# A change to a kernel

A Trainium2 kernel in Tile for eight cores. Each change is traced through the code before it is run; then its result is given, and at the end why.

## The inputs

From the reference program:

~~~python
kernel_name = 'mk_decoder_postln_d1_seqx_r4_af434f'
~~~

The reference program's inputs, by name, type and shape, before any split over the cores:

~~~text
x: bfloat16 [8, 256, 512]
ctx_512: bfloat16 [8, 256, 128]
L0_attn_w_in: bfloat16 [2048, 512]
L0_attn_w_out: bfloat16 [512, 1024]
L0_attn_conv_w: bfloat16 [1024, 1, 4]
L0_attn_conv_b: bfloat16 [1024]
L0_attn_D: bfloat16 [1024]
L0_xattn_Wq: bfloat16 [512, 512]
L0_xattn_Wkv_expand: bfloat16 [1024, 128]
L0_xattn_Wout: bfloat16 [512, 512]
L0_ffn_W_router: bfloat16 [512, 8]
L0_ffn_We_gate: bfloat16 [8, 512, 352]
L0_ffn_We_up: bfloat16 [8, 512, 352]
L0_ffn_We_down: bfloat16 [8, 352, 512]
L0_ffn_Ws_gate: bfloat16 [512, 704]
L0_ffn_Ws_up: bfloat16 [512, 704]
L0_ffn_Ws_down: bfloat16 [704, 512]
~~~

## The kernel

This version passes the check below.

~~~python
import concourse.bass as bass
import concourse.tile as tile
from concourse import mybir
from concourse.masks import make_identity
from concourse.libnrt import PhysicalAddress
from concourse.replica_groups import get_dma_mask_from_physical, logical_to_physical_core_id
BF = mybir.dt.bfloat16
F32 = mybir.dt.float32
ACT = mybir.ActivationFunctionType
ALU = mybir.AluOpType
AX = mybir.AxisListType
NEG = -1.0e30
CAP = 64
def input_shard_spec():
    b = ("core_a", "core_b", "hbm")
    h, ab = "hbm", ("core_a", "core_b")
    return {"x": (b, None, None), "ctx_512": (b, None, None), "L0_attn_w_out": (None, b), "L0_attn_D": (b,),
            "L0_xattn_Wq": (h, ab), "L0_xattn_Wout": (h, ab), "L0_xattn_Wkv_expand": (b, None)}
def weave(*gens):
    live = list(gens)
    while live:
        for g in list(live):
            try:
                next(g)
                yield
            except StopIteration:
                live.remove(g)
def drain(*gens):
    for g in gens:
        for _ in g:
            pass
def kernel(tc, ins, outs):
    nc = tc.nc
    out = outs[0]
    V, S, G, T, D = nc.vector, nc.scalar, nc.gpsimd, nc.tensor, nc.sync
    with tc.sbuf_pool(name="w", bufs=1) as wp, tc.sbuf_pool(name="a", bufs=1) as ap_, \
            tc.sbuf_pool(name="r", bufs=4) as rp, tc.psum_pool(name="ps", bufs=8) as pp:
        def ps(shape, dtype=F32):
            return pp.tile(shape, dtype, name="ps", tag="ps")
        flip = [0]
        def evac(o, i):
            flip[0] ^= 1
            if flip[0]:
                V.tensor_copy(o, i)
            else:
                S.copy(o, i)
        ident = wp.tile([128, 128], BF, name="ident")
        make_identity(nc, ident[:])
        x_sb = ap_.tile([128, 2, 512], BF, name="x_sb")
        D.dma_start(out=x_sb[:], in_=ins["x"][0].rearrange("(t p) c -> p t c", p=128))
        wo_s = wp.tile([128, 4, 128], BF, name="wo_s")
        D.dma_start(out=wo_s[:], in_=ins["L0_attn_w_out"].rearrange("(k p) d -> p k d", p=128))
        wq_s = wp.tile([128, 2, 128], BF, name="wq_s")
        S.dma_start(out=wq_s[:], in_=ins["L0_xattn_Wq"].rearrange("(k p) d -> p k d", p=128))
        wx_s = wp.tile([128, 2, 128], BF, name="wx_s")
        S.dma_start(out=wx_s[:], in_=ins["L0_xattn_Wout"].rearrange("(k p) d -> p k d", p=128))
        wkv_s = wp.tile([128, 128], BF, name="wkv_s")
        S.dma_start(out=wkv_s[:], in_=ins["L0_xattn_Wkv_expand"][:, :])
        dd = wp.tile([128, 1], BF, name="dd")
        G.dma_start(out=dd[:], in_=ins["L0_attn_D"].rearrange("(p k) -> p k", k=1), allow_slow_non_contiguous=True)
        win_n = wp.tile([128, 16, 512], BF, name="win_n", tag="A")
        win_src = ins["L0_attn_w_in"].rearrange("(k p) c -> p k c", p=128)
        for i in range(8):
            (S if i % 2 else D).dma_start(out=win_n[:, 2 * i:2 * i + 2, :], in_=win_src[:, 2 * i:2 * i + 2, :])
        cwr = wp.tile([8, 4 * 128], BF, name="cwr")
        G.dma_start(out=cwr[:], in_=ins["L0_attn_conv_w"].rearrange("(k p) o j -> k (p o j)", p=128))
        cbr = wp.tile([8, 128], BF, name="cbr")
        G.dma_start(out=cbr[:], in_=ins["L0_attn_conv_b"].rearrange("(k p) -> k p", p=128))
        ctx_sb = ap_.tile([128, 2, 128], BF, name="ctx_sb")
        D.dma_start(out=ctx_sb[:], in_=ins["ctx_512"][0].rearrange("(t p) c -> p t c", p=128))
        wr = wp.tile([128, 4, 8], BF, name="wr")
        D.dma_start(out=wr[:], in_=ins["L0_ffn_W_router"].rearrange("(k p) e -> p k e", p=128))
        wsg = wp.tile([128, 4, 704], BF, name="wsg")
        D.dma_start(out=wsg[:], in_=ins["L0_ffn_Ws_gate"].rearrange("(k p) h -> p k h", p=128))
        wsu = wp.tile([128, 4, 704], BF, name="wsu")
        D.dma_start(out=wsu[:], in_=ins["L0_ffn_Ws_up"].rearrange("(k p) h -> p k h", p=128))
        wsd = wp.tile([128, 6, 512], BF, name="wsd")
        V.memset(wsd[0:64, 5, :], 0.0)
        D.dma_start(out=wsd[:, 0:5, :], in_=ins["L0_ffn_Ws_down"][0:640, :].rearrange("(k p) h -> p k h", p=128))
        D.dma_start(out=wsd[64:128, 5, :], in_=ins["L0_ffn_Ws_down"][640:704, :])
        weg = wp.tile([128, 4, 2816], BF, name="weg")
        weu = wp.tile([128, 4, 2816], BF, name="weu")
        wed = wp.tile([128, 8, 3, 512], BF, name="wed", tag="A")
        wed_src = ins["L0_ffn_We_down"]
        for e in range(8):
            D.dma_start(out=weg[:, :, 352 * e:352 * e + 352], in_=ins["L0_ffn_We_gate"][e].rearrange("(k p) h -> p k h", p=128))
            D.dma_start(out=weu[:, :, 352 * e:352 * e + 352], in_=ins["L0_ffn_We_up"][e].rearrange("(k p) h -> p k h", p=128))
        for i in range(2):
            es = slice(4 * i, 4 * i + 4)
            for c in range(2):
                D.dma_start(out=wed[:, es, c, :], in_=wed_src[es, 128 * c:128 * c + 128, :].rearrange("e p c -> p e c"))
            D.dma_start(out=wed[32:128, es, 2, :], in_=wed_src[es, 256:352, :].rearrange("e p c -> p e c"))
        mask = wp.tile([128, 4, 128], BF, name="mask")
        G.memset(mask[:], 0.0)
        G.affine_select(out=mask[:], in_=mask[:], compare_op=ALU.is_ge, fill=NEG, base=0, pattern=[[0, 4], [-1, 128]], channel_multiplier=1)
        tri = wp.tile([128, 128], BF, name="tri")
        G.memset(tri[:], 1.0)
        G.affine_select(out=tri[:], in_=tri[:], compare_op=ALU.is_ge, fill=0.0, base=0, pattern=[[1, 128]], channel_multiplier=-1)
        iota_f = wp.tile([128, CAP], F32, name="iota_f")
        G.iota(iota_f[:], pattern=[[1, CAP]], base=1, channel_multiplier=0, allow_small_or_imprecise_dtypes=True)
        iota = wp.tile([128, CAP], BF, name="iota")
        V.tensor_copy(iota[:], iota_f[:])
        sel4 = wp.tile([128, 4, 128], BF, name="sel4")
        V.tensor_copy(sel4[:, :, :], ident[:, 0:4].unsqueeze(2).broadcast_to([128, 4, 128]))
        for r in range(1, 4):
            V.tensor_copy(sel4[32 * r:32 * r + 32, :, :], ident[32 * r:32 * r + 32, 32 * r:32 * r + 4].unsqueeze(2).broadcast_to([32, 4, 128]))
        mhalf = wp.tile([128, 1], F32, name="mhalf")
        V.memset(mhalf[:], -0.5)
        mine = wp.tile([128, 1152], BF, name="mine")
        every = wp.tile([128, 8, 1152], BF, name="every")
        xT = wp.tile([128, 4, 256], BF, name="xT", tag="XT")
        p = ps([128, 4, 256], BF)
        for t in range(2):
            for c in range(4):
                T.transpose(p[:, c, 128 * t:128 * t + 128], x_sb[:, t, 128 * c:128 * c + 128], ident[:])
        V.tensor_copy(xT[:, 0:2], p[:, 0:2])
        S.copy(xT[:, 2:4], p[:, 2:4])
        p = ps([128, 8, 128], BF)
        p2 = ps([128, 128], BF)
        for c in range(4):
            T.transpose(p[:, c, :], wo_s[:, c, :], ident[:])
        for c in range(2):
            T.transpose(p[:, 4 + c, :], wq_s[:, c, :], ident[:])
            T.transpose(p[:, 6 + c, :], wx_s[:, c, :], ident[:])
        T.transpose(p2[:], wkv_s[:], ident[:])
        V.tensor_scalar(mine[:, 0:512], p[:, 0:4, :].rearrange("p a b -> p (a b)"), dd[:], None, op0=ALU.mult)
        S.copy(mine[:, 512:1024], p[:, 4:8, :].rearrange("p a b -> p (a b)"))
        V.tensor_copy(mine[:, 1024:1152], p2[:])
        with tc.collective(replica_groups=[list(range(8))], shared_outs=[every[:]], sems=1) as cc:
            cc.remote_dma_broadcast_einops(every[:], mine[:], remote_sem=cc.sems[0], repeat="R p f -> S p R f")
            cc.wait_inc(cc.sems[0], 16, acquire=[every[:]])
        cw = wp.tile([128, 5, 8], F32, name="cw")
        p = ps([128, 5, 8], BF)
        for j in range(4):
            T.transpose(p[:, j, :], cwr[:].rearrange("k (p j) -> k p j", j=4)[:, :, j], ident[0:8, 0:8])
        T.transpose(p[:, 4, :], cbr[:], ident[0:8, 0:8])
        V.tensor_copy(cw[:], p[:])
        diag = wp.tile([128, 8, 4, 128], BF, name="diag", tag="DG")
        def mkdiag(dt):
            for k in range(4):
                (V if k < 2 else G).tensor_scalar(diag[:, dt, k, :], ident[:], cw[:, k, dt:dt + 1], None, op0=ALU.mult)
        winT = wp.tile([128, 4, 2048], BF, name="winT", tag="B")
        xi = wp.tile([128, 8, 260], BF, name="xi", tag="XI")
        V.memset(xi[:, :, 0:4], 0.0)
        sg = wp.tile([128, 8, 256], BF, name="sg", tag="SG")
        hT = ap_.tile([128, 8, 256], BF, name="hT")
        def win_T(i):
            p = ps([128, 4, 256], BF)
            for j in range(2):
                for c in range(4):
                    T.transpose(p[:, c, 128 * j:128 * j + 128], win_n[:, 2 * i + j, 128 * c:128 * c + 128], ident[:])
            evac(winT[:, :, 256 * i:256 * i + 256], p[:])
        def inproj(i):
            p = ps([128, 2, 256])
            for j in range(2):
                o = 256 * i + 128 * j
                for c in range(4):
                    T.matmul(p[:, j, :], winT[:, c, o:o + 128], xT[:, c, :], start=(c == 0), stop=(c == 3))
            if i < 4:
                V.tensor_copy(xi[:, 2 * i:2 * i + 2, 4:260], p[:])
            else:
                S.activation(sg[:, 2 * i - 8:2 * i - 6, :], p[:], ACT.Silu)
        def conv(i):
            p = ps([128, 2, 256])
            for j in range(2):
                dt = 2 * i + j
                for k in range(4):
                    T.matmul(p[:, j, :], diag[:, dt, k, :], xi[:, dt, 1 + k:257 + k], start=(k == 0), stop=(k == 3))
            sc = rp.tile([128, 2, 256], BF, name="sc", bufs=2)
            for j in range(2):
                dt = 2 * i + j
                S.activation(sc[:, j, :], p[:, j, :], ACT.Silu, bias=cw[:, 4, dt:dt + 1])
            V.tensor_tensor(hT[:, 2 * i:2 * i + 2, :], sc[:], sg[:, 2 * i:2 * i + 2, :], op=ALU.mult)
        for i in range(8):
            win_T(i)
            mkdiag(i)
            if i:
                inproj(i - 1)
            if i >= 5:
                conv(i - 5)
        inproj(7)
        conv(3)
        ctxT = ap_.tile([128, 256], BF, name="ctxT")
        kT = ap_.tile([128, 4, 256], BF, name="kT")
        va = ap_.tile([128, 2, 16, 33], BF, name="va")
        def ctx_kv():
            p = ps([128, 2, 128], BF)
            for t in range(2):
                T.transpose(p[:, t, :], ctx_sb[:, t, :], ident[:])
            evac(ctxT[:], p[:].rearrange("p a b -> p (a b)"))
            yield
            for i in range(2):
                p = ps([128, 2, 256])
                for j in range(2):
                    T.matmul(p[:, j, :], every[:, 2 * i + j, 1024:1152], ctxT[:], start=True, stop=True)
                evac(kT[:, 2 * i:2 * i + 2, :], p[:])
            V.memset(va[:, :, :, 32:33], 1.0)
            for t in range(2):
                p = ps([128, 16, 32])
                T.matmul(p[:].rearrange("p a b -> p (a b)"), ctxT[:, 128 * t:128 * t + 128], every[:, 4:8, 1024:1152], start=True, stop=True)
                evac(va[:, t, :, 0:32], p[:])
        def ln_stats(v):
            st = rp.tile([128, 6], F32, name="st")
            V.bn_stats(st[:], v)
            mv = rp.tile([128, 2], F32, name="mv")
            V.bn_aggr(mv[:], st[:])
            rs = rp.tile([128, 1], F32, name="rs")
            V.tensor_scalar(rs[:], mv[:, 1:2], 1e-5, None, op0=ALU.add)
            G.tensor_tensor(rs[:], rs[:], mhalf[:], op=ALU.pow)
            return mv, rs
        def layernorm_split(v, hi, lo):
            mv, rs = ln_stats(v)
            V.tensor_scalar(hi, v, mv[:, 0:1], rs[:], op0=ALU.subtract, op1=ALU.mult)
            nb = rp.tile([128, 1], F32, name="nb")
            V.scalar_tensor_tensor(nb[:], mv[:, 0:1], -1.0, rs[:], op0=ALU.mult, op1=ALU.mult)
            y32 = rp.tile([128, 512], F32, name="y32", bufs=2)
            S.activation(y32[:], v, ACT.Identity, bias=nb[:], scale=rs[:])
            G.tensor_tensor(lo, y32[:], hi, op=ALU.subtract)
        def transpose_act(dst, src):
            p = ps([128, 4, 128], BF)
            for c in range(4):
                T.transpose(p[:, c, :], src[:, 128 * c:128 * c + 128], ident[:])
            evac(dst, p[:])
        x1h = ap_.tile([128, 2, 512], BF, name="x1h")
        x1l = ap_.tile([128, 2, 512], BF, name="x1l")
        x1T = ap_.tile([128, 2, 4, 128], BF, name="x1T")
        def outproj(t):
            p = ps([128, 512])
            T.matmul(p[:], ident[:], x_sb[:, t, :], start=True, stop=False)
            for k in range(8):
                T.matmul(p[:], hT[:, k, 128 * t:128 * t + 128], every[:, k, 0:512], start=False, stop=(k == 7))
            layernorm_split(p[:], x1h[:, t, :], x1l[:, t, :])
        outproj(0)
        outproj(1)
        drain(ctx_kv())
        x2h = ap_.tile([128, 2, 512], BF, name="x2h")
        x2l = ap_.tile([128, 2, 512], BF, name="x2l")
        x2T = ap_.tile([128, 2, 4, 128], BF, name="x2T")
        x2lT = wp.tile([128, 2, 4, 128], BF, name="x2lT", tag="XT")
        pT0 = wp.tile([128, 2, 16, 128], BF, name="pT0", tag="DG")
        pT1 = wp.tile([128, 16, 128], BF, name="pT1", tag="C")
        G.memset(wed[0:32, :, 2, :], 0.0)
        isd = 1.0 / (32.0 ** 0.5)
        def attention(t):
            nk = 128 * (t + 1)
            tp = 4 if t == 0 else 2
            transpose_act(x1T[:, t], x1h[:, t, :])
            yield
            qT = rp.tile([128, 4, 128], BF, name="qT", bufs=2)
            p = ps([128, 4, 128])
            for j in range(4):
                for c in range(4):
                    T.matmul(p[:, j, :], every[:, 2 * c + j // 2, 512 + 128 * (j % 2):640 + 128 * (j % 2)], x1T[:, t, c, :], start=(c == 0), stop=(c == 3))
            evac(qT[:], p[:])
            yield
            nm = rp.tile([128, 4, 32], BF, name="nm", bufs=2)
            V.memset(nm[:], 0.0)
            for t0 in range(0, 4, tp):
                banks = [ps([128, tp, nk]) for r in range(4)]
                for r in range(4):
                    T.matmul(banks[r][:, :, nk - 128:nk], ident[:], mask[:, 0:tp, :], start=True, stop=False, skip_group_check=True)
                for j in range(tp):
                    for r in range(4):
                        rr = slice(32 * r, 32 * r + 32)
                        T.matmul(banks[r][:, j, :], qT[rr, t0 + j, :], kT[rr, t0 + j, 0:nk], start=False, stop=(j == tp - 1), skip_group_check=True)
                for r in range(4):
                    V.tensor_reduce(nm[:, r, t0:t0 + tp], banks[r][:], axis=AX.X, op=ALU.max, negate=True)
                yield
            p = ps([128, 128], BF)
            T.transpose(p[:], nm[:].rearrange("p a b -> p (a b)"), ident[:])
            nmT = rp.tile([128, 128], BF, name="nmT", bufs=2)
            V.tensor_copy(nmT[:], p[:])
            pT = [pT0[:, t], pT1[:]][0:t + 1]
            for kt in range(t + 1):
                yield
                ks = slice(128 * kt, 128 * kt + 128)
                banks = [ps([128, 4, 128]) for r in range(4)]
                for j in range(4):
                    for r in range(4):
                        rr = slice(32 * r, 32 * r + 32)
                        T.matmul(banks[r][:, j, :], kT[rr, j, ks], qT[rr, j, :], start=(j == 0), stop=False, skip_group_check=True)
                for j in range(4):
                    for r in range(4):
                        rr = slice(32 * r, 32 * r + 32)
                        T.matmul(banks[r][:, j, :], sel4[rr, j, :], nmT[rr, :], start=False, stop=(j == 3), skip_group_check=True)
                for r in range(4):
                    pr = pT[kt][:, 4 * r:4 * r + 4, :]
                    S.activation(pr, banks[r][:], ACT.Exp, scale=isd)
                    if kt == t:
                        G.affine_select(out=pr, in_=pr, compare_op=ALU.is_ge, fill=0.0, base=0, pattern=[[0, 4], [1, 128]], channel_multiplier=-1)
            yield
            po = [ps([128, 8, 33]), ps([128, 8, 33])]
            for h in range(16):
                r, j = h % 4, h // 4
                for kt in range(t + 1):
                    T.matmul(po[h // 8][:, h % 8, :], pT[kt][:, 4 * r + j, :], va[:, kt, h, :], start=(kt == 0 and h % 8 == 0), stop=(kt == t), skip_group_check=True)
            o_n = rp.tile([128, 16, 32], BF, name="o_n", bufs=2)
            rc = rp.tile([128, 16], F32, name="rc")
            for i, q in enumerate(po):
                V.reciprocal(rc[:, 8 * i:8 * i + 8], q[:, :, 32])
                V.tensor_tensor(o_n[:, 8 * i:8 * i + 8, :], q[:, :, 0:32], rc[:, 8 * i:8 * i + 8].unsqueeze(2).broadcast_to([128, 8, 32]), op=ALU.mult)
            yield
            oT = rp.tile([128, 4, 128], BF, name="oT", bufs=2)
            transpose_act(oT[:], o_n[:].rearrange("p a b -> p (a b)"))
            yield
            p = ps([128, 512])
            T.matmul(p[:], ident[:], x1h[:, t, :], start=True, stop=False)
            T.matmul(p[:], ident[:], x1l[:, t, :], start=False, stop=False)
            for c in range(4):
                T.matmul(p[:], oT[:, c, :], every[:, 2 * c:2 * c + 2, 768:1024], start=False, stop=(c == 3))
            layernorm_split(p[:], x2h[:, t, :], x2l[:, t, :])
            yield
            transpose_act(x2T[:, t], x2h[:, t, :])
            yield
            transpose_act(x2lT[:, t], x2l[:, t, :])
        def router(t, st):
            p = ps([128, 8])
            for c in range(4):
                T.matmul(p[:], x2T[:, t, c, :], wr[:, c, :], start=(c == 0), stop=False)
            for c in range(4):
                T.matmul(p[:], x2lT[:, t, c, :], wr[:, c, :], start=False, stop=(c == 3))
            lg = rp.tile([128, 8], F32, name="lg")
            V.tensor_copy(lg[:], p[:])
            m8 = rp.tile([128, 8], F32, name="m8")
            V.max(m8[:], lg[:])
            mk = rp.tile([128, 8], BF, name="mk")
            V.tensor_scalar(mk[:], lg[:], m8[:, 1:2], None, op0=ALU.is_ge)
            ex = rp.tile([128, 8], F32, name="ex")
            V.tensor_scalar(ex[:], lg[:], m8[:, 0:1], None, op0=ALU.subtract)
            sm = rp.tile([128, 1], F32, name="sm")
            S.activation(ex[:], ex[:], ACT.Exp, accum_out=sm[:])
            yield
            p = ps([128, 8])
            T.matmul(p[:], tri[:], mk[:], start=True, stop=True)
            pos = rp.tile([128, 8], BF, name="pos")
            V.tensor_tensor(pos[:], p[:], mk[:], op=ALU.mult)
            P = rp.tile([128, 8, CAP], BF, name="P", bufs=2)
            V.tensor_tensor(P[:], iota[:].unsqueeze(1).broadcast_to([128, 8, CAP]), pos[:].unsqueeze(2).broadcast_to([128, 8, CAP]), op=ALU.is_equal)
            V.reciprocal(sm[:], sm[:])
            cmb = rp.tile([128, 8], BF, name="cmb")
            V.scalar_tensor_tensor(cmb[:], ex[:], sm[:], mk[:], op0=ALU.mult, op1=ALU.mult)
            Pc = rp.tile([128, 8, CAP], BF, name="Pc", bufs=2)
            G.tensor_tensor(Pc[:], P[:], cmb[:].unsqueeze(2).broadcast_to([128, 8, CAP]), op=ALU.mult)
            st["P"], st["Pc"] = P, Pc
            yield
        def silu_mul(dst, pg, pu, n):
            th = rp.tile([128, n], BF, name="th%d" % n, bufs=2)
            S.activation(th[:], pg, ACT.Tanh, scale=0.5)
            w = rp.tile([128, n], BF, name="w%d" % n, bufs=2)
            V.scalar_tensor_tensor(w[:], th[:], 1.0, pg, op0=ALU.add, op1=ALU.mult)
            V.scalar_tensor_tensor(dst, w[:], 0.5, pu, op0=ALU.mult, op1=ALU.mult)
        def shared(t, st):
            hs = hs_all[:, t]
            st["hs"] = hs
            for g in range(2):
                pg, pu = ps([128, 3, 128]), ps([128, 3, 128])
                for w, p in ((wsg, pg), (wsu, pu)):
                    for j in range(3):
                        o = min(128 * (3 * g + j), 576)
                        for c in range(4):
                            T.matmul(p[:, j, :], w[:, c, o:o + 128], x2T[:, t, c, :], start=(c == 0), stop=(c == 3))
                    yield
                silu_mul(hs[:, 3 * g:3 * g + 3, :].rearrange("p a b -> p (a b)"), pg[:].rearrange("p a b -> p (a b)"), pu[:].rearrange("p a b -> p (a b)"), 384)
        def experts(t, st):
            P, Pc = st["P"], st["Pc"]
            Xg = wp.tile([128, 4, 8 * CAP], BF, name="Xg", tag="SG")
            for c in range(4):
                p = ps([128, 8 * CAP])
                T.matmul(p[:], x2h[:, t, 128 * c:128 * c + 128], P[:].rearrange("p e s -> p (e s)"), start=True, stop=True)
                evac(Xg[:, c, :], p[:])
            yield
            PcT = rp.tile([128, 4, 128], BF, name="PcT", bufs=1)
            transpose_act(PcT[:], Pc[:].rearrange("p e s -> p (e s)"))
            hr = wp.tile([128, 8, 3, CAP], BF, name="hr", tag="Q1")
            for i in range(4):
                pg, pu = ps([128, 2, 3, CAP]), ps([128, 2, 3, CAP])
                for w, p in ((weg, pg), (weu, pu)):
                    for j in range(2):
                        e = 2 * i + j
                        for k in range(3):
                            o = 352 * e + min(128 * k, 224)
                            for c in range(4):
                                T.matmul(p[:, j, k, :], w[:, c, o:o + 128], Xg[:, c, CAP * e:CAP * e + CAP], start=(c == 0), stop=(c == 3))
                    yield
                f = "p a b c -> p (a b c)"
                silu_mul(hr[:, 2 * i:2 * i + 2].rearrange(f), pg[:].rearrange(f), pu[:].rearrange(f), 384)
            Y = wp.tile([128, 4, 512], BF, name="Y", tag="XI")
            for i in range(4):
                p = ps([128, 512])
                for k in range(3):
                    for j in range(2):
                        T.matmul(p[64 * j:64 * j + 64, :], hr[:, 2 * i + j, k, :], wed[:, 2 * i + j, k, :], start=(k == 0), stop=(k == 2), skip_group_check=True)
                evac(Y[:, i, :], p[:])
                yield
            hs = st["hs"]
            p = ps([128, 512])
            T.matmul(p[:], ident[:], x2h[:, t, :], start=True, stop=False)
            for k in range(6):
                T.matmul(p[:], hs[:, k, :], wsd[:, k, :], start=False, stop=False)
            for i in range(4):
                T.matmul(p[:], PcT[:, i, :], Y[:, i, :], start=False, stop=(i == 3))
            mv, rs = ln_stats(p[:])
            y = ap_.tile([128, 512], BF, name="y%d" % t)
            V.tensor_scalar(y[:], p[:], mv[:, 0:1], rs[:], op0=ALU.subtract, op1=ALU.mult)
            st["y"] = y
        def gather_all(t, y):
            ev = wp.tile([128, 8, 512], BF, name="ev%d" % t, tag="B")
            with tc.collective(replica_groups=[list(range(8))], shared_outs=[ev[:]], sems=1) as cc:
                cc.remote_dma_broadcast_einops(ev[:], y[:], remote_sem=cc.sems[0], repeat="R p f -> S p R f")
                cc.wait_inc(cc.sems[0], 16, acquire=[ev[:]])
            for r in range(0, 8, 4):
                (D if r else S).dma_start(out=out[r:r + 4, 128 * t:128 * t + 128, :].rearrange("r p c -> p r c"), in_=ev[:, r:r + 4, :])
        hs_all = wp.tile([128, 2, 6, 128], BF, name="hs", tag="Q2")
        s0, s1 = {}, {}
        def chain(*fs):
            for f in fs:
                yield from f() if callable(f) else f
        def lag(n):
            for _ in range(n):
                yield
        drain(weave(chain(attention(0), weave(router(0, s0), shared(0, s0)), lambda: experts(0, s0)), chain(lag(3), attention(1), router(1, s1))))
        gather_all(0, s0["y"])
        drain(shared(1, s1))
        drain(experts(1, s1))
        gather_all(1, s1["y"])
~~~

## The check

Each version is built for the chip and then run in the instruction-level simulator with its race detector on. The run must end, and the outputs must be finite and agree with the reference within bounds. A version can fail by a data race, a semaphore race, a deadlock, NaN or inf, wrong values, a read of memory that it has not written, or a refusal by the build. The simulator fills memory that was never written with NaN and refuses most reads of bytes that still belong to an earlier tile. Tile gives a tile its slot at its first write; tiles of one tag take their slots in the order in which the code first writes them, while other ready work may be reordered; a deadlock over slots is found when the kernel is built. The race detector takes semaphore waits and drains, with what follows from them, as order. Queue order serves between TensorE's matmuls and transposes, except in the row-tile case below; on another engine it does not order a compute instruction's write after an earlier compute instruction's read, whatever the distance. It also counts as data races, when nothing orders them, two engines on one PSUM bank and 32-partition quadrant, reads included; two matmuls from different row tiles of one tiling mode into one bank and quadrant; and two Pool instructions in which different Q7 cores both read or both write the same 16 partitions, the cores being counted from each operand's start partition. A wait on an engine's compute instruction covers its earlier compute instructions. Most reads of SBUF or PSUM bytes last written under another tensor's name are refused, padding included.

## Change 1, to the kernel above

~~~diff
--- before.py
+++ after.py
@@ -106,7 +106,7 @@
             V.tensor_copy(sel4[32 * r:32 * r + 32, :, :], ident[32 * r:32 * r + 32, 32 * r:32 * r + 4].unsqueeze(2).broadcast_to([32, 4, 128]))
         mhalf = wp.tile([128, 1], F32, name="mhalf")
         V.memset(mhalf[:], -0.5)
-        mine = wp.tile([128, 1152], BF, name="mine")
+        mine = wp.tile([128, 1152], BF, name="mine", tag="Q1")
         every = wp.tile([128, 8, 1152], BF, name="every")
         xT = wp.tile([128, 4, 256], BF, name="xT", tag="XT")
         p = ps([128, 4, 256], BF)
@@ -123,63 +123,75 @@
             T.transpose(p[:, 4 + c, :], wq_s[:, c, :], ident[:])
             T.transpose(p[:, 6 + c, :], wx_s[:, c, :], ident[:])
         T.transpose(p2[:], wkv_s[:], ident[:])
-        V.tensor_scalar(mine[:, 0:512], p[:, 0:4, :].rearrange("p a b -> p (a b)"), dd[:], None, op0=ALU.mult)
+        V.tensor_scalar(mine[:, 0:512], p[:, 0:4, :].rearrange("p a b -> p (a b)"), dd[:], 0.25, op0=ALU.mult, op1=ALU.mult)
         S.copy(mine[:, 512:1024], p[:, 4:8, :].rearrange("p a b -> p (a b)"))
         V.tensor_copy(mine[:, 1024:1152], p2[:])
         with tc.collective(replica_groups=[list(range(8))], shared_outs=[every[:]], sems=1) as cc:
             cc.remote_dma_broadcast_einops(every[:], mine[:], remote_sem=cc.sems[0], repeat="R p f -> S p R f")
             cc.wait_inc(cc.sems[0], 16, acquire=[every[:]])
-        cw = wp.tile([128, 5, 8], F32, name="cw")
-        p = ps([128, 5, 8], BF)
+        cw = wp.tile([128, 4, 8], F32, name="cw")
+        p = ps([128, 4, 8], BF)
         for j in range(4):
             T.transpose(p[:, j, :], cwr[:].rearrange("k (p j) -> k p j", j=4)[:, :, j], ident[0:8, 0:8])
-        T.transpose(p[:, 4, :], cbr[:], ident[0:8, 0:8])
+        selb = wp.tile([8, 8, 128], BF, name="selb", tag="Q2")
+        V.tensor_copy(selb[:], ident[0:8, 0:8].unsqueeze(2).broadcast_to([8, 8, 128]))
         V.tensor_copy(cw[:], p[:])
         diag = wp.tile([128, 8, 4, 128], BF, name="diag", tag="DG")
         def mkdiag(dt):
             for k in range(4):
                 (V if k < 2 else G).tensor_scalar(diag[:, dt, k, :], ident[:], cw[:, k, dt:dt + 1], None, op0=ALU.mult)
         winT = wp.tile([128, 4, 2048], BF, name="winT", tag="B")
-        xi = wp.tile([128, 8, 260], BF, name="xi", tag="XI")
-        V.memset(xi[:, :, 0:4], 0.0)
-        sg = wp.tile([128, 8, 256], BF, name="sg", tag="SG")
-        hT = ap_.tile([128, 8, 256], BF, name="hT")
+        xi = [wp.tile([128, 8, 132], BF, name="xi%d" % t, tag="XI%d" % t) for t in range(2)]
+        V.memset(xi[0][:, :, 0:4], 0.0)
+        hT = [ap_.tile([128, 8, 128], BF, name="hT%d" % t) for t in range(2)]
         def win_T(i):
             p = ps([128, 4, 256], BF)
             for j in range(2):
                 for c in range(4):
                     T.transpose(p[:, c, 128 * j:128 * j + 128], win_n[:, 2 * i + j, 128 * c:128 * c + 128], ident[:])
             evac(winT[:, :, 256 * i:256 * i + 256], p[:])
-        def inproj(i):
-            p = ps([128, 2, 256])
-            for j in range(2):
-                o = 256 * i + 128 * j
-                for c in range(4):
-                    T.matmul(p[:, j, :], winT[:, c, o:o + 128], xT[:, c, :], start=(c == 0), stop=(c == 3))
-            if i < 4:
-                V.tensor_copy(xi[:, 2 * i:2 * i + 2, 4:260], p[:])
-            else:
-                S.activation(sg[:, 2 * i - 8:2 * i - 6, :], p[:], ACT.Silu)
-        def conv(i):
-            p = ps([128, 2, 256])
-            for j in range(2):
-                dt = 2 * i + j
-                for k in range(4):
-                    T.matmul(p[:, j, :], diag[:, dt, k, :], xi[:, dt, 1 + k:257 + k], start=(k == 0), stop=(k == 3))
-            sc = rp.tile([128, 2, 256], BF, name="sc", bufs=2)
-            for j in range(2):
-                dt = 2 * i + j
-                S.activation(sc[:, j, :], p[:, j, :], ACT.Silu, bias=cw[:, 4, dt:dt + 1])
-            V.tensor_tensor(hT[:, 2 * i:2 * i + 2, :], sc[:], sg[:, 2 * i:2 * i + 2, :], op=ALU.mult)
-        for i in range(8):
-            win_T(i)
-            mkdiag(i)
-            if i:
-                inproj(i - 1)
-            if i >= 5:
-                conv(i - 5)
-        inproj(7)
-        conv(3)
+        def glu1(z):
+            th = rp.tile([128, 512], F32, name="th", tag="th", bufs=2)
+            S.activation(th[:], z, ACT.Tanh, scale=0.5)
+            w = rp.tile([128, 512], BF, name="w", tag="w", bufs=4)
+            V.scalar_tensor_tensor(w[:], th[:], 1.0, z, op0=ALU.add, op1=ALU.mult)
+            return w
+        def mixer(t):
+            ts_ = slice(128 * t, 128 * t + 128)
+            sg = []
+            for g in (0, 1, 2, 3):
+                p = ps([128, 4, 128])
+                for j in range(4):
+                    if t == 0 and j % 2 == 0:
+                        win_T(2 * g + j // 2)
+                        mkdiag(2 * g + j // 2)
+                        yield
+                for j in range(4):
+                    o = 512 * g + 128 * j
+                    for c in range(4):
+                        T.matmul(p[:, j, :], winT[:, c, o:o + 128], xT[:, c, ts_], start=(c == 0), stop=(c == 3))
+                if g < 2:
+                    evac(xi[t][:, 4 * g:4 * g + 4, 4:132], p[:])
+                    if t == 0:
+                        G.tensor_copy(xi[1][:, 4 * g:4 * g + 4, 0:4], xi[0][:, 4 * g:4 * g + 4, 128:132])
+                else:
+                    sg.append(glu1(p[:].rearrange("p a b -> p (a b)")))
+                yield
+            for g in range(2):
+                p = ps([128, 4, 128])
+                T.matmul(p[:], cbr[:], selb[:, 4 * g:4 * g + 4, :], start=True, stop=False, skip_group_check=True)
+                for j in range(4):
+                    for k in range(4):
+                        T.matmul(p[:, j, :], diag[:, 4 * g + j, k, :], xi[t][:, 4 * g + j, 1 + k:129 + k], start=False, stop=(k == 3), skip_group_check=True)
+                sc = glu1(p[:].rearrange("p a b -> p (a b)"))
+                V.tensor_tensor(hT[t][:, 4 * g:4 * g + 4, :].rearrange("p a b -> p (a b)"), sc[:], sg[g][:], op=ALU.mult)
+                yield
+            p = ps([128, 512])
+            T.matmul(p[:], ident[:], x_sb[:, t, :], start=True, stop=False)
+            for k in range(8):
+                T.matmul(p[:], hT[t][:, k, :], every[:, k, 0:512], start=False, stop=(k == 7))
+            layernorm_split(p[:], x1h[:, t, :], x1l[:, t, :])
+            yield
         ctxT = ap_.tile([128, 256], BF, name="ctxT")
         kT = ap_.tile([128, 4, 256], BF, name="kT")
         va = ap_.tile([128, 2, 16, 33], BF, name="va")
@@ -224,21 +236,12 @@
         x1h = ap_.tile([128, 2, 512], BF, name="x1h")
         x1l = ap_.tile([128, 2, 512], BF, name="x1l")
         x1T = ap_.tile([128, 2, 4, 128], BF, name="x1T")
-        def outproj(t):
-            p = ps([128, 512])
-            T.matmul(p[:], ident[:], x_sb[:, t, :], start=True, stop=False)
-            for k in range(8):
-                T.matmul(p[:], hT[:, k, 128 * t:128 * t + 128], every[:, k, 0:512], start=False, stop=(k == 7))
-            layernorm_split(p[:], x1h[:, t, :], x1l[:, t, :])
-        outproj(0)
-        outproj(1)
-        drain(ctx_kv())
         x2h = ap_.tile([128, 2, 512], BF, name="x2h")
         x2l = ap_.tile([128, 2, 512], BF, name="x2l")
         x2T = ap_.tile([128, 2, 4, 128], BF, name="x2T")
         x2lT = wp.tile([128, 2, 4, 128], BF, name="x2lT", tag="XT")
-        pT0 = wp.tile([128, 2, 16, 128], BF, name="pT0", tag="DG")
-        pT1 = wp.tile([128, 16, 128], BF, name="pT1", tag="C")
+        pTb = wp.tile([128, 2, 16, 128], BF, name="pTb", tag="DG")
+        pTa = wp.tile([128, 16, 128], BF, name="pTa", tag="C")
         G.memset(wed[0:32, :, 2, :], 0.0)
         isd = 1.0 / (32.0 ** 0.5)
         def attention(t):
@@ -270,7 +273,7 @@
             T.transpose(p[:], nm[:].rearrange("p a b -> p (a b)"), ident[:])
             nmT = rp.tile([128, 128], BF, name="nmT", bufs=2)
             V.tensor_copy(nmT[:], p[:])
-            pT = [pT0[:, t], pT1[:]][0:t + 1]
+            pT = [pTa[:]] if t == 0 else [pTb[:, 0], pTb[:, 1]]
             for kt in range(t + 1):
                 yield
                 ks = slice(128 * kt, 128 * kt + 128)
@@ -344,9 +347,9 @@
             st["P"], st["Pc"] = P, Pc
             yield
         def silu_mul(dst, pg, pu, n):
-            th = rp.tile([128, n], BF, name="th%d" % n, bufs=2)
+            th = rp.tile([128, n], F32, name="th", tag="th", bufs=2)
             S.activation(th[:], pg, ACT.Tanh, scale=0.5)
-            w = rp.tile([128, n], BF, name="w%d" % n, bufs=2)
+            w = rp.tile([128, n], BF, name="w", tag="w", bufs=4)
             V.scalar_tensor_tensor(w[:], th[:], 1.0, pg, op0=ALU.add, op1=ALU.mult)
             V.scalar_tensor_tensor(dst, w[:], 0.5, pu, op0=ALU.mult, op1=ALU.mult)
         def shared(t, st):
@@ -384,7 +387,7 @@
                     yield
                 f = "p a b c -> p (a b c)"
                 silu_mul(hr[:, 2 * i:2 * i + 2].rearrange(f), pg[:].rearrange(f), pu[:].rearrange(f), 384)
-            Y = wp.tile([128, 4, 512], BF, name="Y", tag="XI")
+            Y = wp.tile([128, 4, 512], BF, name="Y", tag="XI0")
             for i in range(4):
                 p = ps([128, 512])
                 for k in range(3):
@@ -418,7 +421,9 @@
         def lag(n):
             for _ in range(n):
                 yield
-        drain(weave(chain(attention(0), weave(router(0, s0), shared(0, s0)), lambda: experts(0, s0)), chain(lag(3), attention(1), router(1, s1))))
+        drain(mixer(0))
+        drain(weave(chain(attention(0), weave(router(0, s0), shared(0, s0)), lambda: experts(0, s0)),
+                    chain(weave(mixer(1), ctx_kv()), attention(1), router(1, s1))))
         gather_all(0, s0["y"])
         drain(shared(1, s1))
         drain(experts(1, s1))
~~~

### Trace

1. The hunks in order.
   - `mine` joins tag Q1, shared with `hr`.
   - The `mine[:, 0:512]` scaling gains a second factor, 0.25.
   - `cw` shrinks to `[128, 4, 8]`. `selb` is new in tag Q2, shared with `hs`.
   - `xi` and `hT` are split per row tile, `xi` in tags XI0 and XI1. `sg` goes, and the SiLU becomes `glu1` over tags `th` and `w`.
   - `inproj`, `conv` and `outproj` become `mixer(t)`.
   - `pTb` takes tag DG, `pTa` takes tag C, and `Y` moves to XI0.
   - `silu_mul` uses the shared `th` (F32) and `w` (bufs=4).
   - `drain(ctx_kv())` is removed. `ctx_kv()` is now woven with `mixer(1)`, beside `attention(0)`. `lag(3)` is unused.

2. Arithmetic of `glu1`. `w = (tanh(z/2)+1)*z` equals 2·silu(z). `sc*sg` therefore carries 4, and `hT` meets `every[:, k, 0:512]`, which carries 0.25. The factors cancel.

3. Conv bias. `cbr[:]` is `[8,128]` and `selb[:, 4g:4g+4, :]` is `[8,4,128]`, so the output at (m, j, n) is `cbr[4g+j, m]`. One bank holds 4·128·4 = 2048 B. The `start=True` matmul covers the whole bank, so the later `start=False` matmuls add to set bits, which is what the Trainium skill's PSUM page describes for an accumulation group. This is right.

4. Halo. `xi[0]` columns 4:132 hold 128 tokens, and `xi[1]` columns 0:4 take `xi[0]` 128:132. Tap k reads `1+k:129+k`, with last column 131. `G.tensor_copy` has both operands in SBUF, legal for Pool. `xi[0]` 0:4 is memset, so the halo closes.

5. Space in bytes, since the sum is near the limit. The `wp` and `ap_` tiles run as follows.
   - ident through wkv_s 4608, dd 32, A 24576, cwr 1024, cbr 256, ctx_sb 512, wr 64, wsg and wsu 11264, wsd 6144, weg and weu 45056: 93536.
   - mask, tri, iotas, sel4 and mhalf 2720, Q1 3072, every 18432, XT 2048, cw 128, Q2 3072, DG 8192, B 16384: 147584.
   - XI0 4096, XI1 2112, hT 4096, ctxT 512, kT 2048, va 2112, x1 tiles 6144, x2 tiles 6144, C 4096, SG 4096, y 2048: 185088.

   The `rp` pool:
   - th 4096, w 4096, stats 512, y32 4096, qT 2048, nm and nmT 1024, o_n 2048, rc 256, oT 2048, router smalls 896, P and Pc 4096, PcT 1024: 26240.

   The total is 211328, against about 208 KiB. It fits by about 1,500 B, with any scratch inside `make_identity` not printed.

6. Slot order: can `x2lT` (tag XT) or `hs` (tag Q2) be stuck behind `mixer(1)`? `x2lT` waits for the reads of `xT`, and `hs` for the reads of `selb`. `mixer(1)` reads neither `x2lT` nor `hs`. Its `xT` reads fall in B's steps 1 to 5 and its `selb` reads in steps 6 and 7, while A first writes `x2lT` in step 10. The later tile follows the last reader in code order too. `pTb` in DG is written by `attention(1)`, after `mixer(1)` in the same chain.

7. What waits left with `drain(ctx_kv())`? It wrote `ctxT`, `kT` and `va` wholly before any `attention` instruction was traced. The new order has to be run by hand. Call chain A `attention(0)…` and chain B `weave(mixer(1), ctx_kv())…`; the outer `weave` gives each one `next` in turn.
   - A1: `transpose_act(x1T[:, t], …)`, yield.
   - B1: the inner weave steps `mixer(1)`. With t=1 the `if t == 0 and j % 2 == 0` yields are skipped, so g=0 runs whole, then yields.
   - A2: `qT` matmuls and `evac(qT[:], p[:])`, yield.
   - B2: `ctx_kv` runs to its single `yield`, which stands after `evac(ctxT[:], …)` and before the `kT` loop.
   - A3: mask matmuls, then `T.matmul(banks[r][:, j, :], qT[rr, t0 + j, :], kT[rr, t0 + j, 0:nk], …)` with tp=4, nk=128.
   - B3: `mixer(1)` g=1.
   - A4: `nmT`, then the yield at the head of the `kt` loop.
   - B4: `ctx_kv` resumes and first writes `kT` with `evac(kT[:, 2 * i:2 * i + 2, :], p[:])`, then `va`.

8. Could an earlier write of `kT` exist? `kT = ap_.tile([128, 4, 256], BF, name="kT")` only names it. The sole writer is the `evac` in `ctx_kv`, the sole call of `ctx_kv()` is inside the weave, and `drain(mixer(0))` never touches `kT`. At A3 all 16 score matmuls therefore read columns 0:128 of a tile with no write before them. Dependencies follow traced accesses, so a write traced in B4 cannot feed a read traced in A3; it becomes a write after a read.

9. Reach of this. Tile gives a slot at the first write, so `kT` has no written bytes when A3 reads it. The fault is fixed by the Python order, not by engine timing. The second reader, A5 (`kT[rr, j, ks]`), comes after B4, as does A6's `va`, so only the row-max pass is hit. Were the read let through, NaN would enter `banks`, then `nm`, and later the exponent. The read comes before any NaN output.

10. Remaining places. `th` and `w`: `mixer` keeps two `sg` tiles and one `sc` of 4 slots. A1 to A9 call no `silu_mul`, and `mixer(1)` ends before `shared(0)` takes a `w`. `Y` in XI0 follows every reader of `xi[0]`, all in `mixer(0)`. `mine` in Q1 is sent long before `hr` is written.

11. Weighing. The arithmetic, the space sum and the tag orders close. The `kT` read in step 7 is certain on every schedule, because the weave places it two B steps before the writer. The forecast is a read of memory never written. A refusal at build for reading a tile without a slot is the less likely form of the same fault.

Verdict before the run: it reads memory that it has not written, or goes out of bounds (chance of passing: 3 in 100).

### Result

The version read memory that it had not written, or went out of bounds.

~~~text
concourse.bass_interp.WorkerFailure: Worker process crashed during simulation: 1 (exit code 1), 2 (exit code 1), 3 (exit code 1), 4 (exit code 1), 5 (exit code 1), 6 (exit code 1), 7 (exit code 1), 8 (exit code 1)
Worker 1 raised RuntimeError: Attempt to read data for sbuf tensor kT_242 (id: 42) accessed memory that's uninitialized
(The other workers' errors are in this exception's `raised`, and on stderr.)
~~~

## Trying a fix

Steps 7 and 8 found this fault. The message's `kT_242` is `kT`, which all eight workers read uninitialized, matching the score matmuls of `attention(0)`. A repair must trace `ctx_kv()` wholly before `attention(0)`; weaving it with `mixer(0)` does so and keeps `mixer(1)` beside attention.

~~~diff
--- before.py
+++ after.py
@@ -422,7 +422,7 @@
             for _ in range(n):
                 yield
-        drain(mixer(0))
+        drain(weave(mixer(0), ctx_kv()))
         drain(weave(chain(attention(0), weave(router(0, s0), shared(0, s0)), lambda: experts(0, s0)),
-                    chain(weave(mixer(1), ctx_kv()), attention(1), router(1, s1))))
+                    chain(mixer(1), attention(1), router(1, s1))))
         gather_all(0, s0["y"])
         drain(shared(1, s1))
~~~

The first drain ends only after `ctxT`, `kT` and `va` are written, so every later read has a traced write. No tile is added, so the space total stands. `mixer(1)` now takes seven steps: its `xT` reads end in B4 and its `selb` reads in B6, before `x2lT` in A10 and the later `hs`. The crash hid everything after the first score matmul; the reuse of `mine` and the rounding in `glu1` remain the chief risks. Chance of passing: 86 in 100.

The patched version passed the check.

The run confirms that the `kT` read was the only fault the check found; the patched version was not run on a chip. The patch cures that read, keeping `mixer(1)` beside attention but giving up `ctx_kv()` there. The printed error is Worker 1's alone, so "all eight workers read" is unproven. "must trace `ctx_kv()` wholly" is false: `kT` before A3 and `va` before A6 suffice. `lag(2)` before `attention(0)` would do too (not run).

## Why change 1 failed

The task's check decides: most reads of bytes never written are refused, this matmul's read of `kT` among them, and Tile by itself does not order a read behind a write of the same tile that is traced after it. Before the change, `drain(ctx_kv())` protected every reader.

On hardware the read would return whatever bytes the slot held. They reach only the row maximum `nm`, a shift that the softmax division cancels while the exponentials stay finite and nonzero. Large or NaN bytes could spoil the output (not run).

The trace in hindsight. The forecast was right, by the true cause. Steps 7 and 8 decided it: the turn-by-turn run of `weave`, then the search for any earlier writer. The result settles the doubt left in step 11: the build finished and the simulator refused the read. Step 5's forecast that the tiles fit also held, since the build allocated everything, though no byte count is printed to confirm the sum itself. Step 9 rightly confined the unwritten read to the row-max pass. Step 10's slot claim for `mine` rests on code order without quoting a wait; the patched version passing does not contradict it. No second fault was named, and the patched version met none.

To carry over. When a producer generator that was drained before its consumers is moved into an interleaving, step the interleaver turn by turn and confirm that the bytes of each read are written by accesses traced before it, since Tile by itself does not order a read behind a write of the same tile that is traced after it.
